# A change to a kernel

A Trainium2 kernel in raw Bass. Each change is traced through the code before it is run; then its result is given, and at the end why.

## The inputs

The reference program's inputs, by name, type and shape:

~~~text
x: float32 [16, 256, 128]
ctx_768: float32 [16, 64, 96]
L0_xattn_Wq: float32 [128, 512]
L0_xattn_Wk: float32 [96, 512]
L0_xattn_Wv: float32 [96, 512]
L0_xattn_Wout: float32 [512, 128]
L0_xattn_bout: float32 [128]
L0_ffn_W_router: float32 [128, 8]
L0_ffn_W_gate: float32 [8, 128, 256]
L0_ffn_b_gate: float32 [8, 256]
L0_ffn_W_up: float32 [8, 128, 256]
L0_ffn_b_up: float32 [8, 256]
L0_ffn_W_out: float32 [8, 256, 128]
L0_ffn_b_out: float32 [8, 128]
~~~

## The kernel

This version passes the check below. Parts that the changes do not touch are left out, as marked.

~~~python
from contextlib import ExitStack
import concourse.bass as bass
from concourse import mybir
F32 = mybir.dt.float32
F32R = mybir.dt.float32r
U32 = mybir.dt.uint32
ALU = mybir.AluOpType
ACT = mybir.ActivationFunctionType
AX_X = mybir.AxisListType.X
P = 128
EPS = 1e-5
NORM_EPS = 1e-8
def xattn_moe_kernel(nc, x, ctx_in, Wq, Wk, Wv, Wout, bout, Wr, Wg, bg, Wu, bu, Wo, bo, out):
    NB, SEQ, D = x.shape
    _, J, CD = ctx_in.shape
    INNER = Wq.shape[1]
    DH = 64
    H = INNER // DH
    HP = H // 2
    E, _, M = Wg.shape
    MC = M // P
    TOK = 512
    KT = TOK // P
    BT = TOK // SEQ
    NT = NB * SEQ // TOK
    CH = E * MC
    HB = H // 2
    SCALE = DH ** -0.5
# ... lines 29 to 31 left out
    PAIR = 2 * BT * J
    assert D == P and CH == 16 and J * 2 == P and TOK == 512 and NT % 2 == 0 and E == 8 and BT == 2
    x_t = x.rearrange("(t b) (s p) d -> t p (b s) d", b=BT, p=P)
    out_t = out.rearrange("(t b) (s p) d -> t p (b s) d", b=BT, p=P)
    ctxT_dram = [nc.dram_tensor(f"ctxT_{n}_scratch", (CD, (NT + 1) * BT * J), F32, kind="Internal").ap() for n in ("hi", "lo")]
    w_dram = nc.dram_tensor("expert_weights_scratch", (E, TOK), F32, kind="Internal").ap()
    with ExitStack() as stack:
# ... lines 39 to 42 left out
        ident = sb("ident", [P, P])
        wg_hi = sb("wg_hi", [P, CH, P], F32R)
        wg_lo = sb("wg_lo", [P, CH, P], F32R)
        wu_hi = sb("wu_hi", [P, CH, P], F32R)
        wu_lo = sb("wu_lo", [P, CH, P], F32R)
        wo_hi = sb("wo_hi", [P, CH, D], F32R)
        wo_lo = sb("wo_lo", [P, CH, D], F32R)
        m_hi = sb("m_hi", [CD, H, D], F32R)
        m_lo = sb("m_lo", [CD, H, D], F32R)
        n_hi = sb("n_hi", [CD, H, D], F32R)
        n_lo = sb("n_lo", [CD, H, D], F32R)
        wr_raw = sb("wr_raw", [P, E])
        wr_hl = sb("wr_hl", [P, 2, E], F32R)
        bout_col = sb("bout_col", [D, 1])
        bgu_raw = sb("bgu_raw", [2 * CH, P])
        bgu = sb("bgu", [P, 2, CH])
        bo_raw = sb("bo_raw", [3 * E, D])
        bo_hi = sb("bo_hi", [3 * E, D], F32R)
        bo_lo = sb("bo_lo", [3 * E, D], F32R)
        bo_hhl = sb("bo_hhl", [3 * E, D], F32R)
        iota_e = sb("iota_e", [P, KT, E])
        x_raw = sb("x_raw", [P, 2, KT, D])
# ... lines 65 to 71 left out
        rstd = sb("rstd", [P, 2 * KT])
        nmr = sb("nmr", [P, 2 * KT])
        m_half = sb("m_half", [P, 2 * KT])
        xn = sb("xn", [P, KT, D])
        xnT_hi = sb("xnT_hi", [P, TOK], F32R)
        xnT_lo = sb("xnT_lo", [P, TOK], F32R)
        ctxc_hi = sb("ctxc_hi", [CD, PAIR], F32R)
# ... lines 79 to 86 stand in the diff
        b_lo = sb("b_lo", [P, BT, HP, D], F32R)
        s_max = sb("s_max", [P, KT, H])
        probs = sb("probs", [P, KT, H, J])
        r_sum = sb("r_sum", [P, KT, H])
# ... lines 91 to 96 stand in the diff
        xn2T_hi = sb("xn2T_hi", [P, 2, TOK], F32R)
        xn2T_lo = sb("xn2T_lo", [P, 2, TOK], F32R)
# ... lines 99 to 115 left out
        wb = sb("wb", [P, E, TOK])
        ffn_tmp = sb("ffn_tmp", [P, 6, TOK])
        h_hi = sb("h_hi", [P, NHB, TOK], F32R)
        h_lo = sb("h_lo", [P, NHB, TOK], F32R)
        yT_sb = sb("yT_sb", [P, TOK])
        y_out = sb("y_out", [P, KT, D])
# ... lines 122 to 129 left out
        gate_ps = [bank("gate_ps0"), bank("gate_ps1")]
        up_ps = [bank("up_ps0"), bank("up_ps1")]
        y_ps = bank("y_ps")
        T_ps = bank("T_ps")
# ... lines 134 to 141 stand in the diff
            "s_ready s_maxed s_sub exp_done sums_done inv_done norm_done pT_ready pT_hi_done pT_lo_done "
            "ot_ready ot_read ott_ready x1_ready ln2_stats ln2_pow ln2_rstd xn2_ready "
            "x2T_ready x2T_hi x2T_lo router_ready route_step w_steps logits_ready route_exp w_ready wT_ready wT_done "
# ... lines 145 to 148 left out
        S = {n: sem(n) for n in names}
        def wait(eng, name, value):
# ... lines 151 to 164 stand in the diff
                T = pair * 2
                for c in range(5, CH):
# ... lines 167 to 171 left out
            for c in range(5, CH):
                step(NT - 2, c, 0)
            for c in range(CH):
# ... lines 175 to 196 stand in the diff
            sp.dma_start(wr_raw[:, :], Wr).then_inc(S["small_loaded"], 16)
            for n in range(3):
                sp.dma_start(bo_raw[n * E:(n + 1) * E, :], bo).then_inc(S["bo_loaded"], 16)
# ... lines 200 to 205 left out
            sp.wait_ge(S["bo_lo_ready"], 1)
            sp.dma_start(as_f32(bo_hhl[0:2 * E, :]), as_f32(bo_hi[0:2 * E, :])).then_inc(S["bo_ready"], 16)
            sp.dma_start(as_f32(bo_hhl[2 * E:3 * E, :]), as_f32(bo_lo[2 * E:3 * E, :])).then_inc(S["bo_ready"], 16)
            sp.wait_ge(S["prep_ctx_lo"], 2)
# ... lines 210 to 220 stand in the diff
                    at = index(y_of)
                    sp.wait_ge(S["y_added"], y_of + 1)
                    sp.dma_start(out_t[at], y_out[:, :, :]).then_inc(S["y_stored"], 16)
                if c == 7 and live(main) and live(T + 3):
                    at = index(ahead(T + 3))
                    sp.wait_ge(S["x1_ready"], main * 2 + 2)
                    sp.dma_start(x_raw[:, 1 - odd, :, :], x_t[at]).then_inc(S["x_loaded"], 16)
                if c in (8, 10) and live(early):
                    q = (c - 8) // 2
                    sp.wait_ge(S["b_lo_done"], early * 2 + q + 1)
                    wait(sp, "ot_ready", early * 2)
                    for b in range(BT):
                        for par in range(2):
                            for src, dst in ((bs_hi, b_hi), (bs_lo, b_lo)):
                                sp.dma_start(
                                    as_f32(dst[par * J:(par + 1) * J, b, 2 * q:2 * q + 2, :]),
                                    as_f32(src[b * J:(b + 1) * J, 4 * q:4 * q + 4, :]).rearrange(
                                        "p (n r) d -> p n r d", r=2)[:, :, par, :]).then_inc(S["b_moved"], 16)
                if c == 11 and live(early) and live(T + 3) and odd:
                    at = index(ahead(T + 3) * (BT * J))
                    sp.wait_ge(S["b_ready"], early * 2 + 2)
                    cols = slice(at, at + PAIR) if isinstance(T, int) else bass.ds(at, PAIR)
                    sp.dma_start(as_f32(ctxc_hi[:, :]), ctxT_dram[0][:, cols]).then_inc(S["ctxc_loaded"], 16)
                    sp.dma_start(as_f32(ctxc_lo[:, :]), ctxT_dram[1][:, cols]).then_inc(S["ctxc_loaded"], 16)
                if c == 14 and live(main):
                    sp.wait_ge(S["wT_done"], main + 1)
                    sp.dma_start(w_dram, wT[3 * E:4 * E, :]).then_inc(S["w_saved"], 16)
                    sp.wait_ge(S["w_saved"], main * 16 + 16)
                    if isinstance(main, int) and main == 0:
                        sp.wait_ge(S["w_lo_ready"], 2)
                    for n, (e0, e1) in enumerate(WB_PARTS):
                        if e1 == E:
                            wait(sp, "gw_done", T * CH + CH)
                        sp.dma_start(wb[:, e0:e1, :], w_dram[e0:e1, :].partition_broadcast(P)
                                     ).then_inc(S[f"wb_loaded{n}"], 16)
# ... lines 256 to 262 stand in the diff
                nc.tensor.matmul(o, w_h, m_h, start=start, stop=False)
# ... lines 264 to 282 stand in the diff
            ctx_raw = x1[:, :, :, :].rearrange("p a k d -> p (a k d)")[:, 0:8 * CD].rearrange("p (s c) -> p s c", c=CD)
            for n in range(2):
                for s in range(4):
# ... lines 286 to 294 stand in the diff
                for q in range(HP):
                    last = nc.tensor.matmul((S_ps, O_ps)[par][0:CD, q * D:(q + 1) * D],
# ... lines 297 to 302 stand in the diff
                    last = nc.tensor.matmul(gate_ps[par][0:CD, q * D:(q + 1) * D],
                                            yT_sb[r:r + DH, q * CD:(q + 1) * CD],
# ... lines 305 to 331 stand in the diff
            def attn_out(b):
                w = slice(b * SEQ, (b + 1) * SEQ)
                for q in range(HP):
# ... lines 335 to 342 stand in the diff
                    if c == 0:
                        pe.wait_ge(S["x2T_lo"], T + 1)
                    if c == 0 and isinstance(T, int) and T == 0:
                        pe.wait_ge(S["w_lo_ready"], 3)
                        pe.wait_ge(S["w_hi_ready"], 3)
                    wait(pe, "gate_done", n - 1)
                    mm3(gate_ps[c % 2][:, :], wg_hi[:, c, :], wg_lo[:, c, :], rhs_h, rhs_l).then_inc(S["gate_ready"], 1)
                    wait(pe, "h_done", n - 1)
                    mm3(up_ps[c % 2][:, :], wu_hi[:, c, :], wu_lo[:, c, :], rhs_h, rhs_l).then_inc(S["up_ready"], 1)
                t, d = (T, c - LAG) if c >= LAG else (T - 1, c - LAG + CH)
                if live(t):
# ... lines 354 to 359 left out
                    pe.wait_ge(S["h_lo_done"], t * CH + d + 1)
                    mm3(y_ps[:, :], wo_hi[:, d, :], wo_lo[:, d, :], h_hi[:, d % NHB, :], h_lo[:, d % NHB, :],
                        start=False, stop=(d == CH - 1)).then_inc(S["down_done"], 1)
# ... lines 363 to 398 stand in the diff
                        pe.wait_ge(S["b_moved"], main * 256 + 256)
                        pe.wait_ge(S["pT_lo_done"], main * KT + 2)
# ... lines 401 to 412 left out
                if live(main):
# ... lines 414 to 445 left out
                    if c == 13:
                        pe.wait_ge(S["w_ready"], main + 1)
                        for k in range(KT):
                            last = nc.tensor.transpose(T_ps[0:4 * E, k * P:(k + 1) * P], wst[:, k, :], ident[:, :])
                        last.then_inc(S["wT_ready"], 1)
# ... lines 451 to 457 stand in the diff
        @block.scalar
# ... lines 459 to 485 stand in the diff
                if live(T):
                    n = T * CH + c
                    act.wait_ge(S["gate_ready"], n + 1)
                    wait(act, "gw_done", n - 1)
                    nc.scalar.activation(gate_sb(c), gate_ps[c % 2][:, :], ACT.Silu, bias=bgu[:, 0, c:c + 1]
                                         ).then_inc(S["gate_done"], 1)
                t, d = (T, c - 1) if c >= 1 else (T - 1, CH - 1)
                if live(t):
# ... lines 494 to 503 stand in the diff
                    act.wait_ge(S["ln2_rstd"], main + 1)
                    for k in range(KT):
                        last = nc.scalar.activation(xn2[:, k, :], x1[:, 1 - odd, k, :], ACT.Identity,
# ... lines 507 to 534 stand in the diff
                        act.wait_ge(S["logits_ready"], main + 1)
# ... lines 536 to 550 stand in the diff
                        b = (c - 2) // 2
                        act.wait_ge(S["ot_ready"], main * 2 + b + 1)
                        nc.scalar.activation(ot_sb[:, b * SEQ:(b + 1) * SEQ], O_ps[:, b * SEQ:(b + 1) * SEQ], ACT.Identity,
                                             bias=bout_col[:, 0:1]).then_inc(S["ot_read"], 1)
# ... lines 555 to 559 left out
        def _(pool):
            nc.gpsimd.memset(ident[:, :], 0.0).then_inc(S["ident_ready"], 1)
            pool.wait_ge(S["ident_ready"], 1)
            nc.gpsimd.affine_select(out=ident[:, :], in_=ident[:, :], compare_op=ALU.not_equal, fill=1.0, base=0,
                                    pattern=[[-1, P]], channel_multiplier=1).then_inc(S["ident_ready"], 1)
            nc.gpsimd.memset(m_half[:, :], -0.5).then_inc(S["half_ready"], 1)
            nc.gpsimd.iota(iota_e[:, :, :], [[0, KT], [1, E]], base=0, channel_multiplier=0,
# ... lines 567 to 574 stand in the diff
                        if c == e0 * MC:
                            pool.wait_ge(S[f"wb_loaded{part}"], T * 16 + 16)
                    pool.wait_ge(S["gate_done"], n + 1)
                    wait(pool, "h_done", n - 1)
                    nc.gpsimd.tensor_tensor(gw_sb(c), gate_sb(c), wb[:, c // MC, :], ALU.mult).then_inc(S["gw_done"], 1)
                if live(early):
                    if c == 5:
                        pool.wait_ge(S["ln1_stats"], early * 4 + 4)
                        nc.gpsimd.tensor_tensor(rstd[:, 0:KT], var_eps[:, 0:KT], m_half[:, 0:KT], ALU.pow
                                                ).then_inc(S["ln1_pow"], 1)
# ... lines 585 to 595 stand in the diff
                        nc.gpsimd.tensor_tensor(rstd[:, w], var_eps[:, w], m_half[:, w], ALU.pow
                                                ).then_inc(S["ln2_pow"], 1)
                        pool.wait_ge(S["ln2_pow"], main + 1)
                        nc.gpsimd.tensor_tensor(nmr[:, w], neg_mean[:, w], rstd[:, w], ALU.mult
                                                ).then_inc(S["ln2_rstd"], 1)
# ... lines 601 to 604 left out
                                        ).then_inc(S["norm_done"], 1)
            walk(pool, step)
# ... lines 607 to 629 stand in the diff
                last.then_inc(S[name], 1)
                w = slice(col + ks[0], col + ks[-1] + 1)
                dve.wait_ge(S[name], base + 1)
                V.tensor_tensor(m_diff[:, w], bn[:, w, 1], bn[:, w, 4], ALU.subtract)
                V.tensor_tensor(v_sum[:, w], bn[:, w, 2], bn[:, w, 5], ALU.add).then_inc(S[name], 1)
                dve.wait_ge(S[name], base + 2)
                V.scalar_tensor_tensor(m_sq[:, w], m_diff[:, w], 0.25, m_diff[:, w], ALU.mult, ALU.mult)
                V.tensor_scalar(v_eps[:, w], v_sum[:, w], 1.0 / D, EPS, ALU.mult, ALU.add)
                V.scalar_tensor_tensor(neg_mean[:, w], m_diff[:, w], -0.5, bn[:, w, 4], ALU.mult, ALU.subtract
# ... lines 639 to 659 stand in the diff
                    V.tensor_tensor(y_out[:, :, :].rearrange("p k d -> p (k d)"), T_ps[:, :],
                                    x1[:, 1 - odd, :, :].rearrange("p k d -> p (k d)"), ALU.add).then_inc(S["y_added"], 1)
                if live(main):
                    if c in (5, 6):
# ... lines 664 to 666 left out
                        V.tensor_tensor(x1[:, 1 - odd, 2 * b:2 * b + 2, :],
                                        T_ps[:, b * SEQ:(b + 1) * SEQ].rearrange("p (k d) -> p k d", d=D),
                                        x_raw[:, 1 - odd, 2 * b:2 * b + 2, :], ALU.add).then_inc(S["x1_ready"], 1)
# ... lines 670 to 687 stand in the diff
                        V.tensor_tensor(probs[:, k, :, :], s3, s_max[:, k, :].unsqueeze(2).to_broadcast([P, H, J]),
                                        ALU.subtract).then_inc(S["s_sub"], 1)
                if live(main) and c == 9:
                    dve.wait_ge(S["x2T_hi"], main + 1)
                    split_lo(xn2T_lo[:, 1 - odd, :], T_ps[:, :], xn2T_hi[:, 1 - odd, :]).then_inc(S["x2T_lo"], 1)
                if live(early) and c in (9, 11):
# ... lines 694 to 700 stand in the diff
                    o = O_ps[:, 0:KT * 2 * E].rearrange("p (k a e) -> p k a e", k=KT, a=2)
                    dve.wait_ge(S["router_ready"], main + 1)
                    V.tensor_copy(lg_lo[:, :, :], o[:, :, 1, :]).then_inc(S["route_step"], 1)
# ... lines 704 to 743 left out
                    V.tensor_copy(wT_r[:, :], T_ps[0:4 * E, :]).then_inc(S["wT_done"], 1)
# ... lines 745 to 751 left out
                t, d = (T, c - 2) if c >= 2 else (T - 1, c - 2 + CH)
# ... lines 753 to 762 stand in the diff
                if live(main) and c == 12:
# ... lines 764 to 804 left out
~~~

## The check

Each version is built for the chip and then run in the instruction-level simulator with its race detector on. The run must end, and the outputs must be finite and agree with the reference within bounds. A version can fail by a data race, a semaphore race, a deadlock, NaN or inf, wrong values, a read of memory that it has not written, or a refusal by the build. The simulator fills memory that was never written with NaN and refuses most reads of bytes that still belong to an earlier tile.

## Change 1, to the kernel above

~~~diff
--- before.py
+++ after.py
@@ -79,8 +79,6 @@
         ctxc_lo = sb("ctxc_lo", [CD, PAIR], F32R)
         a_hi = sb("a_hi", [P, 2 * BT, H, J], F32R)
         a_lo = sb("a_lo", [P, 2 * BT, H, J], F32R)
-        ctxT_hi = a_hi[0:CD, :, :, :].rearrange("p b h j -> p (b h j)")[:, 0:NB * J]
-        ctxT_lo = a_lo[0:CD, :, :, :].rearrange("p b h j -> p (b h j)")[:, 0:NB * J]
         bs_hi = sb("bs_hi", [P, H, D], F32R)
         bs_lo = sb("bs_lo", [P, H, D], F32R)
         b_hi = sb("b_hi", [P, BT, HP, D], F32R)
@@ -91,6 +89,8 @@
         r_inv = sb("r_inv", [P, KT, H])
         pT_hi = sb("pT_hi", [P, HP, TOK], F32R)
         pT_lo = sb("pT_lo", [P, HP, TOK], F32R)
+        ctxT_hi = pT_hi[0:CD, :, :].rearrange("p q n -> p (q n)")[:, 0:NB * J]
+        ctxT_lo = pT_lo[0:CD, :, :].rearrange("p q n -> p (q n)")[:, 0:NB * J]
         ot_sb = sb("ot_sb", [P, TOK])
         x1 = sb("x1", [P, 2, KT, D])
         xn2 = sb("xn2", [P, KT, D])
@@ -134,8 +134,8 @@
         S_ps = bank("S_ps")
         O_ps = bank("O_ps")
         names = (
-            "x_loaded attn_w_loaded ctx_loaded small_loaded ffn_w_loaded bo_loaded ident_ready prep_T prep_T_read "
-            "prep_ctx_T prep_ctx_hi prep_ctx_lo prep_fold prep_fold_hi prep_fold_lo ctxT_saved ctxc_loaded bgu_T bgu_ready "
+            "x_loaded wq_loaded wk_loaded wv_loaded wout_loaded ctx_loaded small_loaded ffn_w_loaded bo_loaded ident_ready prep_T wqT_read wkT_read wvT_read "
+            "prep_ctx_T prep_ctx_hi prep_ctx_lo ctxc_lo_done prep_fold prep_fold_hi prep_fold_lo ctxT_saved ctxc_loaded bgu_T bgu_ready "
             "w_hi_ready w_lo_ready wr_hi_ready wr_ready bo_hi_ready bo_lo_ready bo_ready iota_ready half_ready "
             "ln1_stats ln1_pow ln1_rstd xn_ready xT_ready xT_hi xT_lo "
             "a_ready a_hi_done a_lo_done b_ready b_hi_done b_lo_done b_moved "
@@ -151,14 +151,21 @@
             if not isinstance(value, int) or value > 0:
                 eng.wait_ge(S[name], value)
         def live(t):
-            return not isinstance(t, int) or 0 <= t < NT
+            return t is not None and (not isinstance(t, int) or 0 <= t < NT)
+        def first(t):
+            return isinstance(t, int) and t == 0
+        def prologue(t):
+            return isinstance(t, int) and t < 2
         def ahead(t):
             return t if isinstance(t, int) else t % NT
         def walk(eng, step):
-            for c in range(5, CH):
-                step(-2, c, 0)
-            for c in range(CH):
-                step(-1, c, 1)
+            for half, c in PROLOGUE:
+                if half == 0:
+                    step(-2, c, 0)
+                elif half == 1:
+                    step(-1, c, 1, early_on=False)
+                else:
+                    step(-1, c, 1, main_on=False)
             for c in range(5):
                 step(0, c, 0)
             with eng.Fori(0, NT // 2 - 1) as pair:
@@ -175,22 +182,35 @@
                 step(NT - 1, c, 1)
             for c in range(5):
                 step(NT, c, 0)
+        PROLOGUE = (*((0, c) for c in range(5, 13)), (2, 5), (2, 6), (2, 7), (0, 13), (0, 14), (0, 15),
+                    *((1, c) for c in range(7)), (2, 8), (2, 9), (1, 7), (2, 10), (2, 11), (1, 8), (2, 12),
+                    (1, 9), (1, 10), (1, 11), (2, 13), (1, 12), (1, 13), (2, 14), (1, 14), (1, 15), (2, 15))
         def as_f32(ap):
             return ap.bitcast(F32)
         def folded(n):
             return (S_ps, O_ps, gate_ps[0], gate_ps[1])[n][0:CD, :].rearrange("p (q d) -> p q d", d=D)
+        def a_bank(tile, q):
+            return ((O_ps, S_ps, up_ps[0], up_ps[1]) if prologue(tile) else (O_ps, S_ps) * 2)[q]
+        def xT_bank(tile):
+            return up_ps[1] if prologue(tile) else T_ps
+        def s_bank(tile, k):
+            return up_ps[0] if prologue(tile) and k % 2 else S_ps
+        def b_bank(tile, q):
+            return gate_ps[q] if prologue(tile) else O_ps
+        def pT_bank(tile, k):
+            return y_ps if (first(tile) and k % 2) or (prologue(tile) and k == 2 * tile - 2) else T_ps
         block = stack.enter_context(nc.Block())
         @block.sync
         def _(sp):
-            sp.dma_start(x_raw[:, 0, :, :], x_t[0]).then_inc(S["x_loaded"], 16)
-            sp.dma_start(probs[:, 0, :, :].rearrange("p h j -> p (h j)"), Wq).then_inc(S["attn_w_loaded"], 16)
-            sp.dma_start(probs[0:CD, 1, :, :].rearrange("p h j -> p (h j)"), Wk).then_inc(S["attn_w_loaded"], 16)
+            sp.dma_start(probs[:, 0, :, :].rearrange("p h j -> p (h j)"), Wq).then_inc(S["wq_loaded"], 16)
+            sp.dma_start(probs[0:CD, 1, :, :].rearrange("p h j -> p (h j)"), Wk).then_inc(S["wk_loaded"], 16)
             sp.dma_start(x1[:, :, :, :].rearrange("p a k d -> p (a k d)")[:, 0:8 * CD].rearrange("p (s c) -> p s c", c=CD),
                          ctx_in.rearrange("b j c -> (b j) c").rearrange("(s p) c -> p s c", p=P)
                          ).then_inc(S["ctx_loaded"], 16)
-            sp.dma_start(probs[0:CD, 2, :, :].rearrange("p h j -> p (h j)"), Wv).then_inc(S["attn_w_loaded"], 16)
+            sp.dma_start(x_raw[:, 0, :, :], x_t[0]).then_inc(S["x_loaded"], 16)
+            sp.dma_start(probs[0:CD, 2, :, :].rearrange("p h j -> p (h j)"), Wv).then_inc(S["wv_loaded"], 16)
             sp.dma_start(probs[:, 3, :, :].rearrange("p h j -> p (h j)").rearrange("p (s d) -> p s d", d=D),
-                         Wout.rearrange("(s p) d -> p s d", p=P)).then_inc(S["attn_w_loaded"], 16)
+                         Wout.rearrange("(s p) d -> p s d", p=P)).then_inc(S["wout_loaded"], 16)
             sp.dma_start(bgu_raw[0:CH, :], bg.rearrange("e (m p) -> (e m) p", p=P)).then_inc(S["small_loaded"], 16)
             sp.dma_start(bgu_raw[CH:2 * CH, :], bu.rearrange("e (m p) -> (e m) p", p=P)).then_inc(S["small_loaded"], 16)
             sp.dma_start(bout_col[:, :], bout.rearrange("(d a) -> d a", a=1)).then_inc(S["small_loaded"], 16)
@@ -210,11 +230,9 @@
             sp.dma_start(ctxT_dram[0][:, 0:NB * J], as_f32(ctxT_hi)).then_inc(S["ctxT_saved"], 16)
             sp.dma_start(ctxT_dram[1][:, 0:NB * J], as_f32(ctxT_lo)).then_inc(S["ctxT_saved"], 16)
             sp.wait_ge(S["ctxT_saved"], 32)
-            sp.dma_start(as_f32(ctxc_hi[:, :]), ctxT_dram[0][:, 0:PAIR]).then_inc(S["ctxc_loaded"], 16)
-            sp.dma_start(as_f32(ctxc_lo[:, :]), ctxT_dram[1][:, 0:PAIR]).then_inc(S["ctxc_loaded"], 16)
             sp.dma_start(x_raw[:, 1, :, :], x_t[1]).then_inc(S["x_loaded"], 16)
-            def step(T, c, odd):
-                y_of, main, early = T - 1, T + 1, T + 2
+            def step(T, c, odd, main_on=True, early_on=True):
+                y_of, main, early = T - 1, T + 1 if main_on else None, T + 2 if early_on else None
                 def index(t):
                     return t if isinstance(t, int) else sp.snap(t)
                 if c == 4 and live(y_of):
@@ -256,7 +274,7 @@
             walk(sp, step)
             sp.wait_ge(S["y_stored"], NT * 16)
             sp.wait_ge(S["x_loaded"], (NT + 1) * 16)
-            sp.wait_ge(S["ctxc_loaded"], (NT // 2 + 1) * 32)
+            sp.wait_ge(S["ctxc_loaded"], NT // 2 * 32)
         @block.tensor
         def _(pe):
             def mm3(o, w_h, w_l, m_h, m_l, start=True, stop=True):
@@ -264,19 +282,15 @@
                 nc.tensor.matmul(o, w_h, m_l, start=False, stop=False)
                 return nc.tensor.matmul(o, w_l, m_h, start=False, stop=stop)
             pe.wait_ge(S["ident_ready"], 2)
-            pe.wait_ge(S["attn_w_loaded"], 64)
+            pe.wait_ge(S["wq_loaded"], 16)
             for q in range(HP):
                 last = nc.tensor.transpose(gate_ps[0][:, q * P:(q + 1) * P],
                                            probs[:, 0, 2 * q:2 * q + 2, :].rearrange("p h j -> p (h j)"), ident[:, :])
             last.then_inc(S["prep_T"], 1)
+            pe.wait_ge(S["wk_loaded"], 16)
             for q in range(HP):
                 last = nc.tensor.transpose(gate_ps[1][:, q * CD:(q + 1) * CD],
                                            probs[0:CD, 1, 2 * q:2 * q + 2, :].rearrange("p h j -> p (h j)"),
-                                           ident[0:CD, 0:CD])
-            last.then_inc(S["prep_T"], 1)
-            for q in range(HP):
-                last = nc.tensor.transpose(up_ps[0][:, q * CD:(q + 1) * CD],
-                                           probs[0:CD, 2, 2 * q:2 * q + 2, :].rearrange("p h j -> p (h j)"),
                                            ident[0:CD, 0:CD])
             last.then_inc(S["prep_T"], 1)
             pe.wait_ge(S["ctx_loaded"], 16)
@@ -286,9 +300,8 @@
                     last = nc.tensor.transpose((up_ps[1], y_ps)[n][0:CD, s * P:(s + 1) * P], ctx_raw[:, 4 * n + s, :],
                                                ident[:, :])
                 last.then_inc(S["prep_ctx_T"], 1)
-            pe.wait_ge(S["small_loaded"], 64)
-            nc.tensor.transpose(T_ps[:, 0:2 * CH], bgu_raw[:, :], ident[0:2 * CH, 0:2 * CH]).then_inc(S["bgu_T"], 1)
-            pe.wait_ge(S["prep_T_read"], 3)
+            pe.wait_ge(S["wqT_read"], 1)
+            pe.wait_ge(S["wkT_read"], 1)
             wqT = y_out[:, :, :].rearrange("p k d -> p (k d)")
             for par in range(2):
                 r = par * DH
@@ -297,6 +310,14 @@
                                             ot_sb[r:r + DH, q * CD:(q + 1) * CD], wqT[r:r + DH, q * P:(q + 1) * P],
                                             start=True, stop=True)
                 last.then_inc(S["prep_fold"], 1)
+            pe.wait_ge(S["wv_loaded"], 16)
+            for q in range(HP):
+                last = nc.tensor.transpose(up_ps[0][:, q * CD:(q + 1) * CD],
+                                           probs[0:CD, 2, 2 * q:2 * q + 2, :].rearrange("p h j -> p (h j)"),
+                                           ident[0:CD, 0:CD])
+            last.then_inc(S["prep_T"], 1)
+            pe.wait_ge(S["wvT_read"], 1)
+            pe.wait_ge(S["wout_loaded"], 16)
             for par in range(2):
                 r = par * DH
                 for q in range(HP):
@@ -305,27 +326,29 @@
                                             probs[r:r + DH, 3, 2 * q:2 * q + 2, :].rearrange("p h j -> p (h j)"),
                                             start=True, stop=True)
                 last.then_inc(S["prep_fold"], 1)
-            pe.wait_ge(S["prep_fold_lo"], 4)
-            pe.wait_ge(S["bgu_ready"], 1)
+            pe.wait_ge(S["small_loaded"], 64)
+            nc.tensor.transpose(T_ps[:, 0:2 * CH], bgu_raw[:, :], ident[0:2 * CH, 0:2 * CH]).then_inc(S["bgu_T"], 1)
+            pe.wait_ge(S["prep_fold_lo"], 2)
+            pe.wait_ge(S["prep_ctx_lo"], 1)
             def a_piece(early, q, ps):
                 for i in range(2):
                     h = 2 * q + i
                     last = mm3(ps[:, i * PAIR:(i + 1) * PAIR], m_hi[:, h, :], m_lo[:, h, :], ctxc_hi[:, :], ctxc_lo[:, :])
                 last.then_inc(S["a_ready"], 1)
-            def b_piece(odd_tile, q):
+            def b_piece(early, odd_tile, q):
                 w = slice(odd_tile * P, odd_tile * P + P)
-                mm3(O_ps[:, :], ctxc_hi[:, w], ctxc_lo[:, w],
+                mm3(b_bank(early, q)[:, :], ctxc_hi[:, w], ctxc_lo[:, w],
                     n_hi[:, 4 * q:4 * q + 4, :].rearrange("p h d -> p (h d)"),
                     n_lo[:, 4 * q:4 * q + 4, :].rearrange("p h d -> p (h d)")).then_inc(S["b_ready"], 1)
             def scores(early, odd_tile, k):
                 b = odd_tile * BT + k // 2
                 w = slice(k * P, k * P + P)
-                mm3(S_ps[:, :], xnT_hi[:, w], xnT_lo[:, w], a_hi[:, b, :, :].rearrange("p h j -> p (h j)"),
+                mm3(s_bank(early, k)[:, :], xnT_hi[:, w], xnT_lo[:, w], a_hi[:, b, :, :].rearrange("p h j -> p (h j)"),
                     a_lo[:, b, :, :].rearrange("p h j -> p (h j)")).then_inc(S["s_ready"], 1)
             def probs_T(a, k):
                 pe.wait_ge(S["norm_done"], a * KT + k + 1)
                 for q in range(HP):
-                    last = nc.tensor.transpose(T_ps[:, q * P:(q + 1) * P],
+                    last = nc.tensor.transpose(pT_bank(a, k)[:, q * P:(q + 1) * P],
                                                probs[:, k, 2 * q:2 * q + 2, :].rearrange("p h j -> p (h j)"),
                                                ident[:, :])
                 last.then_inc(S["pT_ready"], 1)
@@ -335,8 +358,8 @@
                     last = mm3(O_ps[:, w], b_hi[:, b, q, :], b_lo[:, b, q, :], pT_hi[:, q, w], pT_lo[:, q, w],
                                start=(q == 0), stop=(q == HP - 1))
                 last.then_inc(S["ot_ready"], 1)
-            def step(T, c, odd):
-                y_of, main, early = T - 1, T + 1, T + 2
+            def step(T, c, odd, main_on=True, early_on=True):
+                y_of, main, early = T - 1, T + 1 if main_on else None, T + 2 if early_on else None
                 if live(T):
                     n = T * CH + c
                     rhs_h, rhs_l = xn2T_hi[:, odd, :], xn2T_lo[:, odd, :]
@@ -363,36 +386,47 @@
                 if live(early):
                     if c in (5, 6) and not odd:
                         if c == 5:
-                            pe.wait_ge(S["ctxc_loaded"], early * 16 + 32)
-                            wait(pe, "ot_read", main * 2 + 2)
+                            if first(early):
+                                pe.wait_ge(S["ctxc_lo_done"], 1)
+                            else:
+                                pe.wait_ge(S["ctxc_loaded"], early * 16)
+                            wait(pe, "ot_read", early * 2)
                             wait(pe, "s_sub", early * KT)
-                        else:
+                        elif not prologue(early):
                             pe.wait_ge(S["a_lo_done"], early * 2 + 2)
-                        a_piece(early, 2 * (c - 5), O_ps)
-                        a_piece(early, 2 * (c - 5) + 1, S_ps)
+                        for q in (2 * (c - 5), 2 * (c - 5) + 1):
+                            a_piece(early, q, a_bank(early, q))
                     if c == 7:
                         pe.wait_ge(S["xn_ready"], early + 1)
-                        wait(pe, "x1_ready", main * 2 + 2)
+                        if first(early):
+                            pe.wait_ge(S["a_lo_done"], 4)
+                        elif not prologue(early):
+                            wait(pe, "x1_ready", early * 2)
                         for k in range(KT):
-                            last = nc.tensor.transpose(T_ps[:, k * P:(k + 1) * P], xn[:, k, :], ident[:, :])
+                            last = nc.tensor.transpose(xT_bank(early)[:, k * P:(k + 1) * P], xn[:, k, :], ident[:, :])
                         last.then_inc(S["xT_ready"], 1)
                     if 8 <= c < 8 + KT:
                         k = c - 8
                         if k == 0:
                             pe.wait_ge(S["xT_lo"], early + 1)
                             pe.wait_ge(S["a_lo_done"], early * 2 + 4 if not odd else early * 2 + 2)
-                        else:
+                        elif not prologue(early):
                             pe.wait_ge(S["s_sub"], early * KT + k)
+                        elif k > 1:
+                            pe.wait_ge(S["s_sub"], early * KT + k - 1)
                         scores(early, odd, k)
                     if c in (8, 10):
                         q = (c - 8) // 2
-                        if q == 0:
-                            wait(pe, "ot_read", main * 2 + 2)
+                        if prologue(early):
+                            pe.wait_ge(S["prep_fold_lo"], 4)
+                            wait(pe, "b_lo_done", early * 2)
+                        elif q == 0:
+                            wait(pe, "ot_read", early * 2)
                         else:
                             pe.wait_ge(S["b_lo_done"], early * 2 + 1)
-                        b_piece(odd, q)
+                        b_piece(early, odd, q)
                 if c < 2 and live(main):
-                    pe.wait_ge(S["pT_lo_done"], main * KT + c + 2)
+                    pe.wait_ge(S["pT_lo_done"], main * KT + c + (1 if first(main) else 2))
                     probs_T(main, c + 2)
                 if live(main):
                     if c == 2:
@@ -451,7 +485,12 @@
                 if c >= 14 and live(early):
                     if c == 14 and live(main):
                         pe.wait_ge(S["wT_done"], main + 1)
-                    if c == 15:
+                    if c == 14 and first(early):
+                        pe.wait_ge(S["bgu_ready"], 1)
+                        pe.wait_ge(S["prep_ctx_lo"], 2)
+                    if c == 15 and prologue(early) and not first(early):
+                        pe.wait_ge(S["wT_done"], 1)
+                    elif c == 15 and not first(early):
                         pe.wait_ge(S["pT_lo_done"], early * KT + 1)
                     probs_T(early, c - 14)
             walk(pe, step)
@@ -459,27 +498,37 @@
         def _(act):
             copy = nc.scalar.copy
             act.wait_ge(S["prep_T"], 1)
-            copy(y_out[:, :, :].rearrange("p k d -> p (k d)"), gate_ps[0][:, :]).then_inc(S["prep_T_read"], 1)
-            act.wait_ge(S["prep_T"], 2)
-            copy(ot_sb[:, 0:HP * CD], gate_ps[1][:, 0:HP * CD]).then_inc(S["prep_T_read"], 1)
+            copy(y_out[:, :, :].rearrange("p k d -> p (k d)"), gate_ps[0][:, :]).then_inc(S["wqT_read"], 1)
+            act.wait_ge(S["prep_ctx_T"], 1)
+            copy(ctxc_hi[:, :], up_ps[1][0:CD, 0:PAIR])
+            copy(ctxT_hi[:, 0:512], up_ps[1][0:CD, :]).then_inc(S["prep_ctx_hi"], 1)
+            def fold_hi(n):
+                act.wait_ge(S["prep_fold"], n + 1)
+                dst = (m_hi, m_hi, n_hi, n_hi)[n][:, :, :].rearrange("p (q r) d -> p r q d", r=2)[:, n % 2, :, :]
+                nc.scalar.mul(dst, folded(n), SCALE if n < 2 else 1.0).then_inc(S["prep_fold_hi"], 1)
+            fold_hi(0)
+            fold_hi(1)
             act.wait_ge(S["prep_T"], 3)
-            copy(yT_sb[:, 0:HP * CD], up_ps[0][:, 0:HP * CD]).then_inc(S["prep_T_read"], 1)
-            for n in range(2):
-                act.wait_ge(S["prep_ctx_T"], n + 1)
-                copy(ctxT_hi[:, n * 512:(n + 1) * 512], (up_ps[1], y_ps)[n][0:CD, :]).then_inc(S["prep_ctx_hi"], 1)
+            copy(yT_sb[:, 0:HP * CD], up_ps[0][:, 0:HP * CD]).then_inc(S["wvT_read"], 1)
+            copy(ctxT_hi[:, 512:1024], y_ps[0:CD, :]).then_inc(S["prep_ctx_hi"], 1)
+            def xn_apply(early, odd):
+                act.wait_ge(S["ln1_rstd"], early + 1)
+                act.wait_ge(S["x_loaded"], early * 16 + 16)
+                for k in range(KT):
+                    last = nc.scalar.activation(xn[:, k, :], x_raw[:, odd, k, :], ACT.Identity,
+                                                bias=nmr[:, k:k + 1], scale=rstd[:, k:k + 1])
+                last.then_inc(S["xn_ready"], 1)
+            xn_apply(0, 0)
+            fold_hi(2)
+            fold_hi(3)
             act.wait_ge(S["bgu_T"], 1)
             copy(bgu[:, :, :].rearrange("p a c -> p (a c)"), T_ps[:, 0:2 * CH]).then_inc(S["bgu_ready"], 1)
-            for n in range(4):
-                act.wait_ge(S["prep_fold"], n + 1)
-                dst = (m_hi, m_hi, n_hi, n_hi)[n][:, :, :].rearrange("p (q r) d -> p r q d", r=2)[:, n % 2, :, :]
-                nc.scalar.mul(dst, folded(n),
-                              SCALE if n < 2 else 1.0).then_inc(S["prep_fold_hi"], 1)
             act.wait_ge(S["small_loaded"], 64)
             copy(wr_hl[:, 0, :], wr_raw[:, :]).then_inc(S["wr_hi_ready"], 1)
             act.wait_ge(S["bo_loaded"], 48)
             copy(bo_hi[:, :], bo_raw[:, :]).then_inc(S["bo_hi_ready"], 1)
-            def step(T, c, odd):
-                y_of, main, early = T - 1, T + 1, T + 2
+            def step(T, c, odd, main_on=True, early_on=True):
+                y_of, main, early = T - 1, T + 1 if main_on else None, T + 2 if early_on else None
                 if c == 3 and live(y_of):
                     act.wait_ge(S["down_done"], y_of * CH + CH)
                     copy(yT_sb[:, :], y_ps[:, :]).then_inc(S["y_read"], 1)
@@ -494,10 +543,10 @@
                     act.wait_ge(S["h_done"], t * CH + d + 1)
                     wait(act, "down_done", t * CH + d - NHB + 1)
                     copy(h_hi[:, d % NHB, :], h_sb(d)).then_inc(S["h_hi_done"], 1)
-                if isinstance(T, int) and T == -1 and 2 <= c < 5:
-                    if c == 2:
+                if first(early) and 9 <= c < 12:
+                    if c == 9:
                         act.wait_ge(S["ffn_w_loaded"], 48)
-                    w, src = ((wg_hi, wb[:, 0:4, :]), (wu_hi, wb[:, 4:8, :]), (wo_hi, ffn_tmp[:, 0:4, :]))[c - 2]
+                    w, src = ((wg_hi, wb[:, 0:4, :]), (wu_hi, wb[:, 4:8, :]), (wo_hi, ffn_tmp[:, 0:4, :]))[c - 9]
                     copy(w[:, :, :].rearrange("p c n -> p (c n)"), src.rearrange("p a n -> p (a n)")
                          ).then_inc(S["w_hi_ready"], 1)
                 if live(main) and c == 7:
@@ -507,28 +556,23 @@
                                                     bias=nmr[:, KT + k:KT + k + 1], scale=rstd[:, KT + k:KT + k + 1])
                     last.then_inc(S["xn2_ready"], 1)
                 if live(early):
-                    if c == 6:
-                        act.wait_ge(S["ln1_rstd"], early + 1)
-                        act.wait_ge(S["x_loaded"], early * 16 + 16)
-                        for k in range(KT):
-                            last = nc.scalar.activation(xn[:, k, :], x_raw[:, odd, k, :], ACT.Identity,
-                                                        bias=nmr[:, k:k + 1], scale=rstd[:, k:k + 1])
-                        last.then_inc(S["xn_ready"], 1)
+                    if c == 6 and not first(early):
+                        xn_apply(early, odd)
                     if c in (5, 6) and not odd:
                         for i in range(2):
                             q = 2 * (c - 5) + i
                             act.wait_ge(S["a_ready"], early * 2 + q + 1)
                             copy(a_hi[:, :, 2 * q:2 * q + 2, :].rearrange("p b h j -> p h b j"),
-                                 (O_ps, S_ps)[i][:, :].rearrange("p (h b j) -> p h b j", h=2, j=J)
+                                 a_bank(early, q)[:, :].rearrange("p (h b j) -> p h b j", h=2, j=J)
                                  ).then_inc(S["a_hi_done"], 1)
                     if c == 7:
                         act.wait_ge(S["xT_ready"], early + 1)
-                        copy(xnT_hi[:, :], T_ps[:, :]).then_inc(S["xT_hi"], 1)
+                        copy(xnT_hi[:, :], xT_bank(early)[:, :]).then_inc(S["xT_hi"], 1)
                     if c in (8, 10):
                         q = (c - 8) // 2
                         act.wait_ge(S["b_ready"], early * 2 + q + 1)
                         wait(act, "b_moved", early * 256)
-                        copy(bs_hi[:, 4 * q:4 * q + 4, :].rearrange("p h d -> p (h d)"), O_ps[:, :]
+                        copy(bs_hi[:, 4 * q:4 * q + 4, :].rearrange("p h d -> p (h d)"), b_bank(early, q)[:, :]
                              ).then_inc(S["b_hi_done"], 1)
                 if live(main):
                     if c == 12:
@@ -536,15 +580,15 @@
                         nc.scalar.activation(lg_e[:, :, :], lg_d[:, :, :], ACT.Exp).then_inc(S["route_exp"], 1)
                 if live(early):
                     if c == 12:
-                        act.wait_ge(S["s_sub"], early * KT + KT)
                         for i in range(2):
+                            act.wait_ge(S["s_sub"], early * KT + 2 * i + 2)
                             last = nc.scalar.activation(probs[:, 2 * i:2 * i + 2, :, :], probs[:, 2 * i:2 * i + 2, :, :],
                                                         ACT.Exp)
                             last.then_inc(S["exp_done"], 1)
                 for a, k, on in ((early, c - 14, c >= 14), (main, c + 2, c < 2)):
                     if on and live(a):
                         act.wait_ge(S["pT_ready"], a * KT + k + 1)
-                        copy(pT_hi[:, :, k * P:(k + 1) * P], T_ps[:, :].rearrange("p (q n) -> p q n", q=HP)
+                        copy(pT_hi[:, :, k * P:(k + 1) * P], pT_bank(a, k)[:, :].rearrange("p (q n) -> p q n", q=HP)
                              ).then_inc(S["pT_hi_done"], 1)
                 if live(main):
                     if c in (2, 4):
@@ -567,8 +611,15 @@
                            allow_small_or_imprecise_dtypes=True).then_inc(S["iota_ready"], 1)
             pool.wait_ge(S["small_loaded"], 64)
             pool.wait_ge(S["half_ready"], 1)
-            def step(T, c, odd):
-                main, early = T + 1, T + 2
+            def w_lo(n):
+                hi, lo, src = ((wg_hi, wg_lo, wb[:, 0:4, :]), (wu_hi, wu_lo, wb[:, 4:8, :]),
+                               (wo_hi, wo_lo, ffn_tmp[:, 0:4, :]))[n]
+                pool.wait_ge(S["w_hi_ready"], n + 1)
+                nc.gpsimd.tensor_tensor(lo[:, :, :].rearrange("p c n -> p (c n)"), src.rearrange("p a n -> p (a n)"),
+                                        as_f32(hi[:, :, :].rearrange("p c n -> p (c n)")), ALU.subtract
+                                        ).then_inc(S["w_lo_ready"], 1)
+            def step(T, c, odd, main_on=True, early_on=True):
+                main, early = T + 1 if main_on else None, T + 2 if early_on else None
                 if live(T):
                     n = T * CH + c
                     for part, (e0, _) in enumerate(WB_PARTS):
@@ -585,11 +636,15 @@
                         pool.wait_ge(S["ln1_pow"], early + 1)
                         nc.gpsimd.tensor_tensor(nmr[:, 0:KT], neg_mean[:, 0:KT], rstd[:, 0:KT], ALU.mult
                                                 ).then_inc(S["ln1_rstd"], 1)
+                    if first(early) and c == 9:
+                        w_lo(0)
                     if c in (13, 14, 15):
                         norm(early, c - 13)
                 if live(main):
                     if c == 0:
                         norm(main, 3)
+                    if first(main) and c in (1, 2):
+                        w_lo(c)
                     if c == 6:
                         w = slice(KT, 2 * KT)
                         pool.wait_ge(S["ln2_stats"], main * 4 + 4)
@@ -607,23 +662,6 @@
         @block.vector
         def _(dve):
             V = nc.vector
-            for n in range(2):
-                dve.wait_ge(S["prep_ctx_hi"], n + 1)
-                w = slice(n * 512, (n + 1) * 512)
-                V.tensor_tensor(ctxT_lo[:, w], (up_ps[1], y_ps)[n][0:CD, :], as_f32(ctxT_hi[:, w]), ALU.subtract
-                                ).then_inc(S["prep_ctx_lo"], 1)
-            for n in range(4):
-                dve.wait_ge(S["prep_fold_hi"], n + 1)
-                hi, lo = ((m_hi, m_lo), (m_hi, m_lo), (n_hi, n_lo), (n_hi, n_lo))[n]
-                hi, lo = (w[:, :, :].rearrange("p (q r) d -> p r q d", r=2)[:, n % 2, :, :] for w in (hi, lo))
-                V.scalar_tensor_tensor(lo, folded(n), SCALE if n < 2 else 1.0, as_f32(hi), ALU.mult, ALU.subtract
-                                       ).then_inc(S["prep_fold_lo"], 1)
-            dve.wait_ge(S["wr_hi_ready"], 1)
-            V.tensor_tensor(wr_hl[:, 1, :], wr_raw[:, :], as_f32(wr_hl[:, 0, :]), ALU.subtract).then_inc(S["wr_ready"], 1)
-            dve.wait_ge(S["bo_hi_ready"], 1)
-            V.tensor_tensor(bo_lo[:, :], bo_raw[:, :], as_f32(bo_hi[:, :]), ALU.subtract).then_inc(S["bo_lo_ready"], 1)
-            dve.wait_ge(S["iota_ready"], 1)
-            dve.wait_ge(S["bgu_ready"], 1)
             def stats(src, col, ks, base, name):
                 for k in ks:
                     last = V.bn_stats(bn[:, col + k, :], src(k))
@@ -639,21 +677,48 @@
                                        ).then_inc(S[name], 1)
                 dve.wait_ge(S[name], base + 3)
                 V.tensor_tensor(var_eps[:, w], v_eps[:, w], m_sq[:, w], ALU.add).then_inc(S[name], 1)
+            def ctx_lo(n):
+                dve.wait_ge(S["prep_ctx_hi"], n + 1)
+                w = slice(n * 512, (n + 1) * 512)
+                V.tensor_tensor(ctxT_lo[:, w], (up_ps[1], y_ps)[n][0:CD, :], as_f32(ctxT_hi[:, w]), ALU.subtract
+                                ).then_inc(S["prep_ctx_lo"], 1)
+            def fold_lo(n):
+                dve.wait_ge(S["prep_fold_hi"], n + 1)
+                hi, lo = ((m_hi, m_lo), (m_hi, m_lo), (n_hi, n_lo), (n_hi, n_lo))[n]
+                hi, lo = (w[:, :, :].rearrange("p (q r) d -> p r q d", r=2)[:, n % 2, :, :] for w in (hi, lo))
+                V.scalar_tensor_tensor(lo, folded(n), SCALE if n < 2 else 1.0, as_f32(hi), ALU.mult, ALU.subtract
+                                       ).then_inc(S["prep_fold_lo"], 1)
+            def ln1_stats(early, odd):
+                dve.wait_ge(S["x_loaded"], early * 16 + 16)
+                wait(dve, "ln1_rstd", early)
+                stats(lambda k: x_raw[:, odd, k, :], 0, range(KT), early * 4, "ln1_stats")
+            dve.wait_ge(S["prep_T"], 2)
+            V.tensor_copy(ot_sb[:, 0:HP * CD], gate_ps[1][:, 0:HP * CD]).then_inc(S["wkT_read"], 1)
+            dve.wait_ge(S["prep_ctx_hi"], 1)
+            V.tensor_tensor(ctxc_lo[:, :], up_ps[1][0:CD, 0:PAIR], as_f32(ctxc_hi[:, :]), ALU.subtract
+                            ).then_inc(S["ctxc_lo_done"], 1)
+            ctx_lo(0)
+            ln1_stats(0, 0)
+            fold_lo(0)
+            fold_lo(1)
+            fold_lo(2)
+            fold_lo(3)
+            ctx_lo(1)
+            dve.wait_ge(S["wr_hi_ready"], 1)
+            V.tensor_tensor(wr_hl[:, 1, :], wr_raw[:, :], as_f32(wr_hl[:, 0, :]), ALU.subtract).then_inc(S["wr_ready"], 1)
+            dve.wait_ge(S["bo_hi_ready"], 1)
+            V.tensor_tensor(bo_lo[:, :], bo_raw[:, :], as_f32(bo_hi[:, :]), ALU.subtract).then_inc(S["bo_lo_ready"], 1)
+            dve.wait_ge(S["iota_ready"], 1)
+            dve.wait_ge(S["bgu_ready"], 1)
             def split_lo(lo, full, hi):
                 return V.tensor_tensor(lo, full, as_f32(hi), ALU.subtract)
             ROUTE = 8
-            def step(T, c, odd):
-                y_of, main, early = T - 1, T + 1, T + 2
-                if isinstance(T, int) and T == -1 and 2 <= c < 5:
-                    dve.wait_ge(S["w_hi_ready"], c - 1)
-                    hi, lo, src = ((wg_hi, wg_lo, wb[:, 0:4, :]), (wu_hi, wu_lo, wb[:, 4:8, :]),
-                                   (wo_hi, wo_lo, ffn_tmp[:, 0:4, :]))[c - 2]
-                    split_lo(lo[:, :, :].rearrange("p c n -> p (c n)"), src.rearrange("p a n -> p (a n)"),
-                             hi[:, :, :].rearrange("p c n -> p (c n)")).then_inc(S["w_lo_ready"], 1)
+            def step(T, c, odd, main_on=True, early_on=True):
+                y_of, main, early = T - 1, T + 1 if main_on else None, T + 2 if early_on else None
                 for a, k, on in ((early, 0, c == 15), (main, c + 1, c < 3)):
                     if on and live(a):
                         dve.wait_ge(S["pT_hi_done"], a * KT + k + 1)
-                        split_lo(pT_lo[:, :, k * P:(k + 1) * P], T_ps[:, :].rearrange("p (q n) -> p q n", q=HP),
+                        split_lo(pT_lo[:, :, k * P:(k + 1) * P], pT_bank(a, k)[:, :].rearrange("p (q n) -> p q n", q=HP),
                                  pT_hi[:, :, k * P:(k + 1) * P]).then_inc(S["pT_lo_done"], 1)
                 if c == 4 and live(y_of):
                     dve.wait_ge(S["yT_ready"], y_of + 1)
@@ -670,18 +735,18 @@
                 if live(early):
                     if c == 8:
                         dve.wait_ge(S["xT_hi"], early + 1)
-                        split_lo(xnT_lo[:, :], T_ps[:, :], xnT_hi[:, :]).then_inc(S["xT_lo"], 1)
+                        split_lo(xnT_lo[:, :], xT_bank(early)[:, :], xnT_hi[:, :]).then_inc(S["xT_lo"], 1)
                     if c in (6, 7) and not odd:
                         for i in range(2):
                             q = 2 * (c - 6) + i
                             dve.wait_ge(S["a_hi_done"], early * 2 + q + 1)
                             w = (slice(None), slice(None), slice(2 * q, 2 * q + 2), slice(None))
                             split_lo(a_lo[w].rearrange("p b h j -> p h b j"),
-                                     (O_ps, S_ps)[i][:, :].rearrange("p (h b j) -> p h b j", h=2, j=J),
+                                     a_bank(early, q)[:, :].rearrange("p (h b j) -> p h b j", h=2, j=J),
                                      a_hi[w].rearrange("p b h j -> p h b j")).then_inc(S["a_lo_done"], 1)
                     if 9 <= c < 9 + KT:
                         k = c - 9
-                        s3 = S_ps[:, :].rearrange("p (h j) -> p h j", h=H)
+                        s3 = s_bank(early, k)[:, :].rearrange("p (h j) -> p h j", h=H)
                         dve.wait_ge(S["s_ready"], early * KT + k + 1)
                         V.tensor_reduce(s_max[:, k, :], s3, AX_X, ALU.max).then_inc(S["s_maxed"], 1)
                         dve.wait_ge(S["s_maxed"], early * KT + k + 1)
@@ -694,7 +759,7 @@
                     q = (c - 9) // 2
                     dve.wait_ge(S["b_hi_done"], early * 2 + q + 1)
                     w = slice(4 * q, 4 * q + 4)
-                    split_lo(bs_lo[:, w, :].rearrange("p h d -> p (h d)"), O_ps[:, :],
+                    split_lo(bs_lo[:, w, :].rearrange("p h d -> p (h d)"), b_bank(early, q)[:, :],
                              bs_hi[:, w, :].rearrange("p h d -> p (h d)")).then_inc(S["b_lo_done"], 1)
                 if live(main) and c == 12:
                     at = main * ROUTE
@@ -753,10 +818,8 @@
                 if live(t):
                     dve.wait_ge(S["h_hi_done"], t * CH + d + 1)
                     split_lo(h_lo[:, d % NHB, :], h_sb(d), h_hi[:, d % NHB, :]).then_inc(S["h_lo_done"], 1)
-                if live(early) and c == 5:
-                    dve.wait_ge(S["x_loaded"], early * 16 + 16)
-                    wait(dve, "ln1_rstd", early)
-                    stats(lambda k: x_raw[:, odd, k, :], 0, range(KT), early * 4, "ln1_stats")
+                if live(early) and c == 5 and not first(early):
+                    ln1_stats(early, odd)
                 if live(main) and c == 6:
                     dve.wait_ge(S["x1_ready"], main * 2 + 2)
                     stats(lambda k: x1[:, 1 - odd, k, :], KT, range(KT), main * 4, "ln2_stats")
~~~

### Trace

1. Hunks in order.
- `ctxT_hi/lo` move from `a_hi/a_lo` to `pT_hi/pT_lo`.
- `attn_w_loaded` becomes four load semaphores and `prep_T_read` three. `ctxc_lo_done` is new.
- `live` takes None. `PROLOGUE` splits step(-1) into main and early halves, interleaved with step(-2).
- Helpers choose banks for tiles 0 and 1.
- SP reorders loads, drops the first ctxc DMAs, and ends on `NT // 2 * 32`.
- PE delays the Wv, bgu and n-fold work, and changes its prologue waits.
- ACT fills `ctxc_hi` and runs `xn_apply(0, 0)` early. `w_hi` moves to c 9..11 of tile 0.
- Pool takes over `w_lo`. DVE takes `ot_sb` and `ctxc_lo`, and reorders its preamble.

2. Can `pT_hi` be overwritten while SP still saves `ctxT_hi`? ACT first writes `pT_hi` for tiles at (0,14). PROLOGUE, however, puts (2,6) before (0,14), where ACT runs `xn_apply(1,1)` and waits `x_loaded` >= 32. The second x DMA is issued only after `sp.wait_ge(S["ctxT_saved"], 32)`. DVE waits the same 32 at (2,5) before writing `pT_lo` at (0,15). Ordered. The view needs 1024 of 2048 elements, so it fits.

3. Preamble transposes: Wq goes to gate0, Wk to gate1, ctx to up1 and y. Folds 0,1 write S and O after `wqT_read` and `wkT_read`. Wv uses untouched up0. Folds 2,3 rewrite gate0 and gate1, whose readers those two waits cover. ACT copies y_ps with no `prep_ctx_T` >= 2 wait, but follows `prep_T` >= 3. PE raises that after both ctx transposes, and the Trainium skill's TensorE page says matmuls complete in program order. Covered.

4. Preamble cycle? ACT `xn_apply(0,0)` needs `ln1_rstd` 1, which Pool makes at (0,5) from `ln1_stats` 4. DVE makes that before `fold_lo(0)`, needing only x and earlier Wk and ctx work. `fold_lo(2)` needs ACT afterwards; `wvT_read` needs folds 0,1, already issued. SP waits `bo_lo_ready` then `prep_ctx_lo` 2, both from DVE's preamble. No cycle appears.

5. `ctxc_hi` has no increment of its own, but the next ACT copy raises `prep_ctx_hi` on the FIFO engine, as with the loops' `last.then_inc`. DVE waits 1, then raises `ctxc_lo_done`, which PE awaits for tile 0. Both halves have writers before the first read.

6. Tile 0, A pieces: q 0..3 use O, S, up0, up1 with no wait at c 6. S and O are free by `prep_fold_lo` >= 2, up0 by `wvT_read`, up1 by `prep_ctx_lo` >= 1. At c 7, `a_lo_done` >= 4 frees up1 for xT. Scores alternate S, up0, S, up0: k=0 follows `xT_lo` 1 and `a_lo_done` 4, k=1 has no further wait but up0 is already free, k=2 waits `s_sub` 1, k=3 waits 2. B pieces use gate0 and gate1 after `prep_fold_lo` 4.

7. Tile 0, pT: k=0 uses T after `bgu_ready`; k=1 uses y after `prep_ctx_lo` 2. At (1,0) k=2 reuses T after `pT_lo_done` 1, and at (1,1) k=3 reuses y after 2. DVE gives the second at (1,0), so nothing circular arises.

8. Tile 1 starts at (2,5). Could Pool replace `rstd` while ACT still reads it for tile 0? `ln1_stats` 8 follows DVE's (0,8) wait on `xT_hi` 1, which follows `xn_ready` 1. Ordered. xT of tile 1 goes to up1, free since `xT_lo` 1; DVE reads it at (2,8), and nothing else uses up1 between. `scores(1,1,0)` lacks an `s_sub` wait, but `xT_lo` 2 comes after DVE's (0,12), so S and up0 are free. `b_lo_done` >= 2 clears both gates, and ACT waits `b_moved` 256 before overwriting `bs_hi`.

9. Does the reordered SP stream stick? At (2,8) it waits `b_lo_done` 3 and `ot_ready` 2. PE made the latter in (1,2) to (1,4), using `b_moved` 256 issued at (0,10). SP (2,11) waits `b_ready` 4, from PE (2,10). None needs a later SP item. SP's tile 1 moves also follow PE's 256 wait through `ot_ready`, so their increments cannot satisfy it early.

10. ctxc counts: (2,11) adds 32; (1,11) has early None and adds none. The loop's odd steps 1..NT-3 add NT/2-1 more, giving NT/2 times 32. Tile 2 waits 32 and tile 4 waits 64. The last wait agrees. x loads remain NT+1, since only (1,7) has live main. The first x increment is waited by DVE before `ctx_lo(1)` and by ACT before `bo_hi`; SP waits on results of both before its second load.

11. Tile 1 end: pT k=0 takes y at (2,14), whose previous reads ended with tile 0's pT_lo, before DVE's later router work and thus before `w_ready`. k=1 takes T after `wT_done` 1. Step(0,0) waits `pT_lo_done` 6 before k=2, freeing y and T; DVE supplies it in that same step. The left-out down-projection lines are not judged.

12. Handoff to T=0: gate0 has no effective `gate_done` wait and up0 no `h_done` wait. PE waits `x2T_lo` 1, made by DVE at (1,9). PROLOGUE places (2,11) and (2,12) earlier, covering the last reads of gate1 and up0; ACT's gate reads precede DVE's. up1 is clear by `xT_lo` 2.

13. `w_lo` on Pool: all operands are SBUF, so the PSUM ban does not apply. It waits `w_hi_ready` n+1, which follows `ffn_w_loaded` 48. SP reloads `wb` only after `w_lo_ready` 2, and PE starts after 3. float32r output from GpSimd is new in the shown lines; the Trainium skill does not list a restriction. That leaves a small build or rounding doubt, not a shown fault.

14. T_ps for main tile 0: x2T follows `xn2_ready`, hence ln2 and `x1_ready` 2, so the ott reads are over. O_ps router writes follow the attention reads by the same chain. Lines 414 to 445 are left out; an unguarded use of None there cannot be seen. Exp waits 2 then 4 for tile 0, and 6 then 8 for tile 1, matching the pairs it reads.

15. Weighing: no printed line gives a race, cycle or count mismatch. The riskiest new access is the `pT_hi` write over `ctxT_hi`, closed by `act.wait_ge(S["x_loaded"], early * 16 + 16)` for early=1 ahead of (0,14). The residual doubt is Pool's float32r output and the hidden lines. The forecast is that the version passes.

Verdict before the run: it passes the check (chance of passing: 83 in 100).

### Result

The version passed the check.

## Why change 1 passed

A near version failed with a data race:

~~~text
PsumBankConflict: PSUM bank conflict (core 0): PE WRITE(T_ps) and the earlier DVE READ(T_ps) both use PSUM bank 5, partitions 0-31, and nothing orders them: the earlier instruction is DVE instruction #106 and engine PE is only synchronized with DVE instructions through #104.
Prior Instruction I-3092 : DVE TensorCopy out=[dt.float32r@wT_r_set:[[512, 32], [1, 512]]] in=[dt.float32@T_ps_set:[[512, 32], [1, 512]]]  update:S[wT_done]++1
[cut]
~~~

From that version to this one (the hunks that bear on the fault; 6 others are left out):

~~~diff
--- before.py
+++ after.py
@@ -183,8 +183,7 @@
             for c in range(5):
                 step(NT, c, 0)
-        PROLOGUE = (*((0, c) for c in range(5, 13)), (2, 5), (2, 6), (2, 7), (0, 13), (0, 14), (0, 15), (1, 0), (1, 1),
-                    (1, 2), (2, 8), (1, 3), (2, 9), (1, 4), (2, 10), (1, 5), (2, 11), (1, 6), (2, 12),
-                    (1, 7), (1, 8), (1, 9), (1, 10), (1, 11), (1, 12), (1, 13), (2, 13), (1, 14), (2, 14),
-                    (1, 15), (2, 15))
+        PROLOGUE = (*((0, c) for c in range(5, 13)), (2, 5), (2, 6), (2, 7), (0, 13), (0, 14), (0, 15),
+                    *((1, c) for c in range(7)), (2, 8), (2, 9), (1, 7), (2, 10), (2, 11), (1, 8), (2, 12),
+                    (1, 9), (1, 10), (1, 11), (2, 13), (1, 12), (1, 13), (2, 14), (1, 14), (1, 15), (2, 15))
         def as_f32(ap):
             return ap.bitcast(F32)
@@ -200,5 +199,5 @@
             return gate_ps[q] if prologue(tile) else O_ps
         def pT_bank(tile, k):
-            return y_ps if first(tile) and k % 2 else T_ps
+            return y_ps if (first(tile) and k % 2) or (prologue(tile) and k == 2 * tile - 2) else T_ps
         block = stack.enter_context(nc.Block())
         @block.sync
@@ -491,5 +489,7 @@
                         pe.wait_ge(S["bgu_ready"], 1)
                         pe.wait_ge(S["prep_ctx_lo"], 2)
-                    if c == 15 and not first(early):
+                    if c == 15 and prologue(early) and not first(early):
+                        pe.wait_ge(S["wT_done"], 1)
+                    elif c == 15 and not first(early):
                         pe.wait_ge(S["pT_lo_done"], early * KT + 1)
                     probs_T(early, c - 14)
~~~

The easiest place to break is the handover of `T_ps` from tile 0's router to tile 1's `probs_T`. At (1,13) PE transposes `wst` into `T_ps`, and DVE copies it to `wT_r`, raising `wT_done`. The usual guard, `pe.wait_ge(S["wT_done"], main + 1)`, needs both `live(early)` and `live(main)`. The split prologue never meets both: (1,14) has early None, (2,14) has main None.

The near version still put tile 1, k=0 in `T_ps`, so no wait covered that copy. The message names the DVE TensorCopy to `wT_r`, instruction #106, with PE synchronized only through #104. The PE write is likely `probs_T(1, 0)`, since its instruction is cut.

One of the printed changes removes the fault, and a second guards k=1; the `PROLOGUE` order changes too, but (2,14) still follows (1,13) in it. `(prologue(tile) and k == 2 * tile - 2)` sends tile 1, k=0 to `y_ps`. `pe.wait_ge(S["wT_done"], 1)` at c 15 guards k=1, which takes `T_ps`. `y_ps` is free: its last earlier reader is tile 0's k=3 split at DVE (1,2), and PE's wait for `xT_lo` 2 at (2,8) follows it.

The message gives the rule: accesses by two engines to one bank and partitions need an order. The Trainium skill's PSUM page says such a PE and VectorE overlap raises `PSUM_COLLISION` on hardware; on a chip this is not run.

The trace in hindsight. Step 11 decided it: tile 1's k=0 takes y, and "k=1 takes T after `wT_done` 1". It did not remark that the ordinary guard vanishes in the split prologue. Its argument for y, through router work and `w_ready`, leans on left-out lines; the printed `xT_lo` 2 wait closes the same point. Step 9's attention timing and step 14's router chain also rest partly on left-out lines. The recounts hold: ctxc increments total NT/2 times 32, x loads NT+1, and the step(0,0) wait is 6. The pass settles, for the build and simulator, the doubt in step 13 over Pool's float32r output and the one in step 14 over None in unseen lines.

To carry over. When a combined pipeline step is split into halves that switch off one tile, list each wait conditional on both tiles being live, and check that every bank it guarded has another wait or another bank.
